# A change to a kernel

A Trainium2 kernel in Tile. Each change is traced through the code before it is run; then its result is given, and at the end why.

## The inputs

From the reference program:

~~~python
kernel_name = 'mk_gnn_resnorm_d1_gnn_r8_a28e6c'
def setup_inputs(seed: int=0):
    np.random.seed(seed)
    _w = jnp.asarray
    def _rec_inputs():
        import jax
        import jax.numpy as jnp
        _gk = jax.random.key(seed)
        x = -0.0005121 + 1.001 * jax.random.normal(jax.random.fold_in(_gk, 1), (6250, 64), jnp.float32)
        src = jax.random.randint(jax.random.fold_in(_gk, 2), (200000,), 0, 6250, jnp.int32)
        dst = jax.random.randint(jax.random.fold_in(_gk, 3), (200000,), 0, 6250, jnp.int32)
        _o = jnp.argsort(dst, stable=True)
        src = src[_o]
        dst = dst[_o]
        edge_attr_32 = 0.000196303 + 1.00016 * jax.random.normal(jax.random.fold_in(_gk, 11), (200000, 32), jnp.float32)
        edge_attr_9 = 1.05584e-05 + 1.00008 * jax.random.normal(jax.random.fold_in(_gk, 12), (200000, 9), jnp.float32)
        node_vec = 0.00452826 + 1.00397 * jax.random.normal(jax.random.fold_in(_gk, 14), (6250,), jnp.float32)
        return (x, src, dst, edge_attr_32, edge_attr_9, node_vec)
    x, src, dst, edge_attr_32, edge_attr_9, node_vec = _rec_inputs()
    def _L0_gnn_setup():
        import jax, jax.numpy as jnp
        import numpy as np
        N = 6250
        E = 100000
        F = 64
        M = 9
        D = 32
        H = 64
        AVG_DEG = E / N
        key = jax.random.key(seed)
        ks = jax.random.split(key, 14)
        features = jax.random.normal(ks[0], (N, F), jnp.float32)
        edge_index = jax.random.randint(ks[1], (2, E), 0, N)
        edge_attr = jax.random.normal(ks[2], (E, D), jnp.float32)
        edge_sh = jax.random.normal(ks[3], (E, M), jnp.float32)
        c_noise = jax.random.normal(ks[4], (N,), jnp.float32)
        W1 = jax.random.normal(ks[5], (D, H), jnp.float32) / np.sqrt(D)
        b1 = jnp.zeros((H,), jnp.float32)
        W2 = jax.random.normal(ks[6], (H, M), jnp.float32) / np.sqrt(H)
        b2 = jnp.zeros((M,), jnp.float32)
        W_tp = jax.random.normal(ks[7], (F, M, F), jnp.float32) / np.sqrt(F * M)
        Wn1 = jax.random.normal(ks[8], (1, H), jnp.float32)
        bn1 = jnp.zeros((H,), jnp.float32)
        Wn2 = jax.random.normal(ks[9], (H, 2 * F), jnp.float32) / np.sqrt(H)
        bn2 = jnp.zeros((2 * F,), jnp.float32)
        return dict(features=features, edge_index=edge_index, edge_attr=edge_attr, edge_sh=edge_sh, c_noise=c_noise, W1=W1, b1=b1, W2=W2, b2=b2, W_tp=W_tp, Wn1=Wn1, bn1=bn1, Wn2=Wn2, bn2=bn2)
    _L0_gnn_all = _L0_gnn_setup()
    _L0_gnn_in = {k: v for k, v in _L0_gnn_all.items() if k in ('W1', 'b1', 'W2', 'b2', 'W_tp', 'Wn1', 'bn1', 'Wn2', 'bn2')}
    del _L0_gnn_all
    return {'x': x, 'src': src, 'dst': dst, 'edge_attr_32': edge_attr_32, 'edge_attr_9': edge_attr_9, 'node_vec': node_vec, 'L0_gnn_W1': _L0_gnn_in['W1'], 'L0_gnn_b1': _L0_gnn_in['b1'], 'L0_gnn_W2': _L0_gnn_in['W2'], 'L0_gnn_b2': _L0_gnn_in['b2'], 'L0_gnn_W_tp': _L0_gnn_in['W_tp'], 'L0_gnn_Wn1': _L0_gnn_in['Wn1'], 'L0_gnn_bn1': _L0_gnn_in['bn1'], 'L0_gnn_Wn2': _L0_gnn_in['Wn2'], 'L0_gnn_bn2': _L0_gnn_in['bn2']}
~~~

## The kernel

This version passes the check below.

~~~python
from contextlib import ExitStack
import concourse.bass as bass
import concourse.tile as tile
from concourse import mybir
from concourse._compat import with_exitstack
F32 = mybir.dt.float32
I32 = mybir.dt.int32
BF16 = mybir.dt.bfloat16
AF = mybir.ActivationFunctionType
ALU = mybir.AluOpType
AX = mybir.AxisListType
P = 128
N, F, M, D, H, E = 6250, 64, 9, 32, 64, 200000
NJ = 49
NPAD = P * NJ
NT = (E + P - 1) // P
KB = 16
NBLK = (NT + KB - 1) // KB
W = 8
WM = W * M
ZT = 8
FB = 2
AHEAD = 6
LB = 2
Q = 3
J = 7
EPS = 1e-5
KH = 8
NROW = NPAD + P
NACC = 4
def rows(ap, n):
    return bass.AP(tensor=ap.tensor, offset=ap.offset, ap=[[0, n]] + [list(s) for s in ap.ap])
def lo_block(g):
    return (g - 1) // 2
def picked(g):
    return Q if g % 2 or g % 8 == 0 else Q - 1
def tiles(g):
    return min(KB, NT - g * KB)
@with_exitstack
def gnn_resnorm_kernel(ctx: ExitStack, tc: tile.TileContext, x, src, dst, dst_row, ea, sh, cn,
                       w1, b1, w2, b2, wtp, wn1, bn1, wn2, bn2, out):
    nc = tc.nc
    consts = ctx.enter_context(tc.tile_pool(name="consts", bufs=1))
    dram = ctx.enter_context(tc.tile_pool(name="dram", bufs=1, space=bass.MemoryType.DRAM))
    src_i = consts.tile([P, NBLK * KB], I32)
    dst_i = consts.tile([P, NBLK * KB], I32)
    w1bd = consts.tile([P, 2 * H], F32)
    b1c = consts.tile([P, 1], F32)
    w2bd = consts.tile([P, 2, M], F32)
    b2r = consts.tile([P, M], F32)
    wtc2 = consts.tile([P, 5, F], F32)
    flag_i = consts.tile([1, 1], I32)
    gam = consts.tile([P, NJ, F], F32)
    xb = consts.tile([P, NJ, F], F32)
    eps = consts.tile([P, 1], F32)
    with ExitStack() as fast:
        loads = fast.enter_context(tc.tile_pool(name="loads", bufs=3))
        work = fast.enter_context(tc.tile_pool(name="work", bufs=2))
        gath = fast.enter_context(tc.tile_pool(name="gath", bufs=AHEAD + 1))
        keep = fast.enter_context(tc.tile_pool(name="keep", bufs=1))
        psum = fast.enter_context(tc.tile_pool(name="psum", bufs=1, space=bass.MemoryType.PSUM))
        late = fast.enter_context(tc.tile_pool(name="late", bufs=2))
        hs, hs_dma = {}, {}
        def gather(g):
            hs[g] = gath.tile([P, KB, F], F32, tag="hs", name=f"hs{g}")
            hs_dma[g] = [nc.gpsimd.indirect_dma_start(
                out=hs[g][:, t - g * KB, :], out_offset=None, in_=x,
                in_offset=bass.IndirectOffsetOnAxis(ap=src_i[:, t:t + 1], axis=0))
                for t in range(g * KB, g * KB + tiles(g) - picked(g))]
        acc = keep.tile([P, NJ, F], F32)
        ident = keep.tile([P, P], F32)
        w2p = keep.tile([P, D], F32)
        b2c = keep.tile([P, 1], F32)
        xs = [keep.tile([P, J, J * F], BF16, name=f"xs{i}") for i in range(3)]
        wi = keep.tile([P, W], F32)
        nf = keep.tile([P, 2 * P], F32)
        lo = keep.tile([P, NBLK], F32)
        nk = keep.tile([P, J], F32)
        li = keep.tile([P, J], F32)
        ones2 = keep.tile([2, P], BF16)
        rel = keep.tile([P, NBLK * KB], F32)
        nid = keep.tile([P, NBLK], F32)
        first_f = keep.tile([KB, NBLK], F32)
        bad = keep.tile([P, 4], F32)
        ext = keep.tile([P, 4], F32)
        C = NBLK * Q
        jl = keep.tile([P, C], F32)
        kd = dram.tile([2, C, P], BF16, name="kd")
        cn_d = dram.tile([P, NJ], F32, name="cn_d")
        cn_v = cn_d.rearrange("p j -> (p j)")
        wn1c = keep.tile([H, 1], F32)
        bn1c = keep.tile([H, 1], F32)
        wn2a = keep.tile([H + 1, 2 * F], F32)
        ht = [keep.tile([H + 1, 4, P], F32, name=f"ht{k}") for k in range(2)]
        def setup_edges(temp):
            nc.vector.memset(w1bd, 0.0)
            nc.vector.memset(w2bd, 0.0)
            nc.sync.dma_start(src_i[:, 0:AHEAD * KB], src[:, 0:AHEAD * KB])
            for q in range(4):
                nc.sync.dma_start(w1bd[q * D:(q + 1) * D, (q % 2) * H:(q % 2 + 1) * H], w1)
            nc.sync.dma_start(src_i[:, AHEAD * KB:], src[:, AHEAD * KB:])
            row_i = temp.tile([1, NBLK * KB], I32)
            nc.scalar.dma_start(row_i, dst[0:1, :])
            first_i = temp.tile([NBLK, KB], I32)
            nc.scalar.dma_start(first_i, dst[0].rearrange("(g k) -> g k", k=KB))
            cn_j = temp.tile([NJ, P], F32)
            nc.scalar.dma_start(cn_j, cn)
            for s in range(2):
                nc.scalar.dma_start(b1c[s * H:(s + 1) * H, :], b1.unsqueeze(1))
            xk = gam.rearrange("p (h l) f -> p h (l f)", h=J)
            x_v = x.rearrange("(p h l) f -> p h (l f)", h=J, l=J)
            for h0, h1 in ((0, 2), (2, 4), (4, 7)):
                nc.scalar.dma_start(xk[:, h0:h1, :], x_v[:, h0:h1, :])
            load(0)
            for s in range(2):
                nc.sync.dma_start(w2bd[s * H:(s + 1) * H, s, :], w2)
            nc.sync.dma_start(dst_i, dst)
            nc.vector.memset(w2p, 0.0)
            nc.vector.memset(b2c, 0.0)
            for s in range(2):
                nc.sync.dma_start(w2p[s * H:(s + 1) * H, s * M:(s + 1) * M], w2)
                for c in range(4):
                    q = c * D + s * M
                    nc.sync.dma_start(b2c[q:q + M, :], b2.unsqueeze(1))
            nc.vector.memset(acc, 0.0)
            for k in range(2):
                nc.vector.memset(ht[k][H:H + 1], 1.0)
            lo_i = temp.tile([P, NBLK], I32)
            nc.gpsimd.iota(lo_i, pattern=[[P, NBLK // 2], [P, 2]], base=-P, channel_multiplier=0)
            n_i = temp.tile([P, 2 * P], I32)
            nc.gpsimd.iota(n_i, pattern=[[1, 2 * P]], base=0, channel_multiplier=0)
            sel_i = temp.tile([KB, P], I32)
            nc.gpsimd.iota(sel_i, pattern=[[1, P]], base=0, channel_multiplier=-W)
            p_i = temp.tile([P, 1], I32)
            nc.gpsimd.iota(p_i, pattern=[[1, 1]], base=0, channel_multiplier=1)
            nk_i = temp.tile([P, J], I32)
            nc.gpsimd.iota(nk_i, pattern=[[P, J]], base=0, channel_multiplier=1)
            for g in range(AHEAD):
                gather(g)
            one = temp.tile([1, 1], F32)
            nc.vector.memset(one, 0.0)
            one_o = temp.tile([1, 1], F32)
            nc.scalar.activation(one_o, one, AF.Silu)
            row_f = temp.tile([1, NBLK * KB], F32)
            nc.scalar.copy(row_f, row_i)
            first_t = temp.tile([NBLK, KB], F32)
            nc.scalar.copy(first_t, first_i)
            nc.vector.memset(ones2, 1.0)
            ones1 = temp.tile([1, P], F32)
            nc.vector.memset(ones1, 1.0)
            nc.vector.memset(eps, EPS)
            nc.vector.tensor_copy(nf, n_i)
            pf = temp.tile([P, 1], F32)
            nc.vector.tensor_copy(pf, p_i)
            nc.vector.tensor_scalar(ident, nf[:, 0:P], pf, None, op0=ALU.is_equal)
            nc.vector.tensor_copy(nk, nk_i)
            nc.vector.tensor_copy(wi, n_i[:, 0:W])
            nc.vector.tensor_copy(li, n_i[:, 0:J])
            s_f = temp.tile([P, NBLK, Q], F32)
            nc.vector.tensor_copy(s_f[:, 0:NBLK - 1, :],
                                  src_i.rearrange("p (g k) -> p g k", k=KB)[:, 0:NBLK - 1, KB - Q:])
            nc.vector.tensor_copy(s_f[:, NBLK - 1, :], src_i[:, NT - Q:NT])
            s_f = s_f.rearrange("p g k -> p (g k)")
            ti = [temp.tile([P, C], I32, name=f"ti{i}") for i in range(2)]
            kp = temp.tile([P, C], F32)
            kh = temp.tile([P, C], F32)
            rest = temp.tile([P, C], F32)
            nc.vector.tensor_scalar(ti[0], s_f, 2675.0, None, op0=ALU.mult)
            nc.vector.tensor_scalar(ti[0], ti[0], 17, None, op0=ALU.logical_shift_right)
            nc.vector.tensor_copy(kp, ti[0])
            nc.vector.scalar_tensor_tensor(rest, kp, -float(J * J), s_f, op0=ALU.mult, op1=ALU.add)
            nc.vector.tensor_scalar(ti[1], rest, 37.0, None, op0=ALU.mult)
            nc.vector.tensor_scalar(ti[1], ti[1], 8, None, op0=ALU.logical_shift_right)
            nc.vector.tensor_scalar(kh, ti[1], float(P), None, op0=ALU.mult)
            for c0 in range(0, C, P):
                n = min(P, C - c0)
                p_kt = psum.tile([P, 2, P], F32, tag=("s", "r", "s")[c0 // P], name=f"p_kt{c0}")
                for i, half in enumerate((kp, kh)):
                    nc.tensor.matmul(p_kt[0:n, i, :], half[:, c0:c0 + n], ident, start=True, stop=True)
                kt = temp.tile([P, 2, P], BF16, name=f"kt{c0}")
                nc.scalar.copy(kt[0:n], p_kt[0:n])
                nc.sync.dma_start(kd[:, c0:c0 + n, :].rearrange("i c e -> c i e"), kt[0:n])
            nc.vector.scalar_tensor_tensor(jl, kh, -float(J) / P, rest, op0=ALU.mult, op1=ALU.add)
            hidden(0)
            p_f = psum.tile([KB, NBLK], F32, tag="r", name="p_f")
            nc.tensor.matmul(p_f, first_t, ident[0:NBLK, 0:NBLK], start=True, stop=True)
            nc.scalar.copy(first_f, p_f)
            rel_v = rel.rearrange("p (a b c) -> p a b c", a=2, b=2)
            dst_v = dst_i.rearrange("p (a b c) -> p a b c", a=2, b=2)
            row_v = row_f.rearrange("p (a b c) -> p a b c", a=2, b=2)
            for a_ in range(2):
                p_b = psum.tile([P, 2, KB * P // 4], F32, tag="p1", name=f"p_b{a_}")
                for b_ in range(2):
                    nc.tensor.matmul(p_b[:, b_, 0:NBLK * KB // 4], ones1, row_v[:, a_, b_, :], start=True, stop=True)
                nc.vector.tensor_sub(rel_v[:, a_], dst_v[:, a_], p_b[:, :, 0:NBLK * KB // 4])
            nc.vector.memset(rel[:, NT:], 0.0)
            if E % P:
                nc.vector.memset(rel[E % P:, NT - 1:NT], 0.0)
            nc.vector.tensor_copy(lo, lo_i)
            sel_a = temp.tile([KB, P], F32)
            nc.vector.tensor_scalar(sel_a, sel_i, -0.5, None, op0=ALU.is_gt)
            sel = temp.tile([KB, P], F32)
            nc.vector.scalar_tensor_tensor(sel, sel_i, W - 0.5, sel_a, op0=ALU.is_lt, op1=ALU.mult)
            pw_i = temp.tile([P, 1], I32)
            nc.vector.tensor_scalar(pw_i, p_i, W - 1, None, op0=ALU.bitwise_and)
            pw = temp.tile([P, 1], F32)
            nc.vector.tensor_copy(pw, pw_i)
            p_nid = psum.tile([P, NBLK], F32, tag="s", name="p_nid")
            nc.tensor.matmul(p_nid, sel, first_f, start=True, stop=True)
            nc.vector.scalar_tensor_tensor(nid, p_nid, pw, lo, op0=ALU.add, op1=ALU.subtract)
            p_cn = psum.tile([P, NJ], F32, tag="r", name="p_cn")
            nc.tensor.matmul(p_cn, cn_j, ident[0:NJ, 0:NJ], start=True, stop=True)
            cn_s = temp.tile([P, NJ], F32)
            nc.scalar.copy(cn_s, p_cn)
            return cn_s
        def setup_nodes(cn_s):
            nc.sync.dma_start(b2r, rows(b2, P))
            for q in range(2):
                n = (M + 1 - q) // 2
                nc.sync.dma_start(wtc2[q * F:(q + 1) * F, 0:n, :], wtp[:, q:M:2, :])
            nc.sync.dma_start(cn_d, cn_s)
            nc.sync.dma_start(wn1c, wn1.rearrange("o h -> h o"))
            nc.sync.dma_start(bn1c, bn1.unsqueeze(1))
            nc.sync.dma_start(wn2a[0:H, :], wn2)
            nc.sync.dma_start(wn2a[H:H + 1, :], bn2.unsqueeze(0))
            gate_load(0)
            nc.sync.dma_start(xb, x.rearrange("(j p) f -> p j f", p=P))
        def split():
            px_ = {}
            def first(h):
                xh = gam[:, h * J:(h + 1) * J, :].rearrange("p l f -> p (l f)")
                px_[h] = psum.tile([P, J * F], F32, tag="pz", name=f"x{h}", bufs=2)
                nc.scalar.copy(px_[h], xh)
                nc.scalar.copy(xs[0][:, h], xh)
                nc.vector.tensor_sub(px_[h], px_[h], xs[0][:, h])
            def second(h):
                nc.scalar.copy(xs[1][:, h], px_[h])
                nc.vector.tensor_sub(xs[2][:, h], px_[h], xs[1][:, h])
            first(0)
            for h in range(J):
                if h + 1 < J:
                    first(h + 1)
                second(h)
                if h == J // 2:
                    keys(0, -1)
        def reach(k):
            if k < 2:
                nc.vector.tensor_reduce(ext[:, k:k + 1], rel, AX.X, (ALU.max, ALU.min)[k])
                return
            at = late.tile([KB, NBLK], F32, tag="at", name="at", bufs=1)
            nc.vector.tensor_sub(at, first_f, lo[0:KB])
            nc.vector.memset(bad, 0.0)
            for i, op in enumerate((ALU.max, ALU.min)):
                nc.vector.tensor_reduce(ext[0:KB, 2 + i:3 + i], at, AX.X, op)
            for i, (n, lim, op) in enumerate(((P, W - 0.5, ALU.is_gt), (P, -0.5, ALU.is_lt),
                                              (KB, 2 * P - W + 0.5, ALU.is_gt), (KB, -0.5, ALU.is_lt))):
                nc.vector.tensor_scalar(bad[0:n, i:i + 1], ext[0:n, i:i + 1], lim, None, op0=op)
            p_bad = psum.tile([1, 4], F32, tag="s", name="p_bad")
            nc.tensor.matmul(p_bad, nf[:, 1:2], bad, start=True, stop=True)
            n_bad = late.tile([1, 1], F32, tag="nb", name="n_bad", bufs=1)
            nc.vector.tensor_reduce(n_bad, p_bad, AX.X, ALU.add)
            nc.vector.tensor_copy(flag_i, n_bad)
        cb = {}
        def gate_load(j0):
            nj = min(4, NJ - j0)
            cb[j0] = loads.tile([H, 4, P], F32, tag="cb", name=f"cb{j0}", bufs=2)
            nc.sync.dma_start(cb[j0][:, :nj].rearrange("h j p -> h (j p)"), rows(cn_v[j0 * P:(j0 + nj) * P], H))
        def gate_hidden(j0):
            nj = min(4, NJ - j0)
            nc.scalar.activation(ht[j0 // 4 % 2][0:H, :nj], cb.pop(j0)[:, :nj], AF.Silu, bias=bn1c, scale=wn1c)
        def gate(j, pe):
            nc.tensor.matmul(pe, ht[j // 4 % 2][:, j % 4], wn2a, start=True, stop=True)
            nc.vector.tensor_scalar(gam[:, j, :], pe[:, 0:F], 1.0, 0.25, op0=ALU.add, op1=ALU.mult)
            nc.vector.tensor_add(xb[:, j, :], xb[:, j, :], pe[:, F:2 * F])
        out_v = out.rearrange("(j p) f -> p j f", p=P)
        def finish(j0, j1):
            finish_nodes(nc, late, eps, acc[:, j0:j1, :], gam[:, j0:j1, :], xb[:, j0:j1, :],
                         out_v[:, j0:j1, :], j0)
        ea_t, sh_t, oh_t, kr_t, st, a, zs = {}, {}, {}, {}, {}, {}, {}
        def load(g):
            n = min(LB, NBLK - g)
            e = loads.tile([P, LB, KB * P // 4], F32, tag="ea", name=f"ea{g}")
            nc.sync.dma_start(e[:, :n, :], ea[g:g + n].rearrange("g p c -> p g c"))
            s = loads.tile([P, LB, KB, M], F32, tag="sh", name=f"sh{g}")
            nc.sync.dma_start(s[:, :n].rearrange("p g k m -> p g (k m)"), sh[g:g + n].rearrange("g p c -> p g c"))
            for i in range(n):
                ea_t[g + i] = e[:, i, :]
                sh_t[g + i] = s[:, i]
        def near(g):
            n = min(LB, NBLK - g)
            o = loads.tile([P, LB * KB, W], F32, tag="oh", name=f"oh{g}")
            nc.vector.tensor_tensor(
                o[:, :n * KB, :], rel[:, g * KB:(g + n) * KB].unsqueeze(2).to_broadcast([P, n * KB, W]),
                wi[:, None, :].to_broadcast([P, n * KB, W]), op=ALU.is_equal)
            for i in range(n):
                oh_t[g + i] = o[:, i * KB:(i + 1) * KB, :]
        def load_keys(g):
            n = min(LB, NBLK - g)
            kr = late.tile([2, LB, Q, P], BF16, tag="kr", name=f"kr{g}")
            nc.sync.dma_start(kr[:, 0:n].rearrange("i g t e -> i (g t) e"), kd[:, g * Q:(g + n) * Q, :])
            for i in range(n):
                kr_t[g + i] = kr[:, i, Q - picked(g + i):, :]
        def hidden(g):
            e = ea_t.pop(g)
            p1 = psum.tile([P, 2, KB * P // 4], F32, tag="p1", name=f"p1_{g}")
            for i in range(2):
                nc.tensor.matmul(p1[:, i, :], w1bd[i * 64:(i + 1) * 64, :], e[i * 64:(i + 1) * 64, :],
                                 start=True, stop=True)
            st[g] = work.tile([P, 2, KB * P // 4], F32, tag="st", name=f"st{g}")
            nc.scalar.activation(st[g], p1, AF.Silu, bias=b1c)
        p2, p2s = {}, {}
        def second(g):
            s = st.pop(g)
            p2[g] = psum.tile([P, 2, 2 * P], F32, tag="s", name=f"p2_{g}")
            for c in range(KB // 4):
                nc.tensor.matmul(p2[g][c * D:(c + 1) * D, 0, :].rearrange("p (i e) -> p i e", i=2), w2p,
                                 s[:, :, c * P:(c + 1) * P], start=True, stop=True)
            p2s[g] = work.tile([P, 2 * P], F32, tag="p2s", name=f"p2s{g}")
            nc.scalar.activation(p2s[g], p2[g][:, 0, :], AF.Identity, bias=b2c)
        def weights(g):
            p, v = p2.pop(g), p2s.pop(g)
            for i in range(2):
                nc.tensor.matmul(p[:, 1, i * P:(i + 1) * P], v[:, i * P:(i + 1) * P], ident, start=True, stop=True)
            sw = p[:, 0, 0:KB * M].rearrange("p (t m) -> p t m", m=M)
            sh = sh_t.pop(g)
            for i in range(2):
                nc.vector.tensor_mul(
                    sw[:, 8 * i:8 * i + 8].rearrange("p (s c) m -> p s c m", s=2),
                    p[:, 1, i * P:(i + 1) * P].rearrange("p (c q) -> p c q", q=D)[:, :, 0:2 * M]
                    .rearrange("p c (s m) -> p s c m", s=2),
                    sh[:, 8 * i:8 * i + 8].rearrange("p (s c) m -> p s c m", s=2))
            a[g] = work.tile([P, KB, M, W], F32, tag="a", name=f"a{g}")
            nc.vector.tensor_mul(a[g], oh_t.pop(g)[:, :, None, :].to_broadcast([P, KB, M, W]),
                                 sw.unsqueeze(3).to_broadcast([P, KB, M, W]))
        hot_k = {}
        def keys(g, j):
            pk = psum.tile([P, Q + 1, P], F32, tag="r", name=f"pk{g}")
            q = picked(g)
            nc.tensor.matmul(pk[:, 0:q, :].rearrange("p t e -> p (t e)"), ones2,
                             kr_t.pop(g).rearrange("i t e -> i (t e)"), start=True, stop=True)
            if 0 <= j < NJ:
                gate(j, pk[:, Q, :])
            hot_k[g] = late.tile([P, Q, J, P], BF16, tag="hot_k", name=f"hot_k{g}")
            nc.vector.tensor_tensor(hot_k[g][:, 0:q], pk[:, 0:q].unsqueeze(2).to_broadcast([P, q, J, P]),
                                    nk[:, None, :, None].to_broadcast([P, q, J, P]), op=ALU.is_equal)
        def pick(g, t):
            q = picked(g)
            if t >= q:
                return
            px = psum.tile([P, J, F], F32, tag="px", name=f"px{g}_{t}", bufs=2)
            for h in range(J):
                for i in range(3):
                    nc.tensor.matmul(px.rearrange("p l f -> p (l f)"), hot_k[g][:, t, h, :],
                                     xs[i][:, h],
                                     start=(h == 0 and i == 0), stop=(h == J - 1 and i == 2))
            xm = late.tile([P, J, F], F32, tag="xm", name=f"xm{g}_{t}")
            c = (g + 1) * Q - q + t
            nc.vector.scalar_tensor_tensor(xm, li.unsqueeze(2).to_broadcast([P, J, F]), jl[:, c:c + 1], px,
                                           op0=ALU.is_equal, op1=ALU.mult)
            nc.vector.tensor_reduce(hs[g][:, tiles(g) - q + t, :], xm.rearrange("p l f -> p f l"), AX.X, ALU.add)
        def sums(g):
            z = zs[g] = work.tile([P, 5, KB, W], F32, tag="zs", name=f"zs{g}")
            if tiles(g) < KB:
                nc.vector.memset(z, 0.0)
            return z
        def windows(g):
            nk = tiles(g)
            hsg, ag = hs.pop(g), a.pop(g)
            z = zs[g] if g in zs else sums(g)
            for k0 in range(0, nk, ZT):
                n = min(ZT, nk - k0)
                pz = psum.tile([P, ZT // 2, M, W], F32, tag="pz", name=f"pz{g}_{k0}", bufs=2)
                for k in range(n):
                    v = k % 2
                    mm = nc.tensor.matmul(pz[v * F:(v + 1) * F, k // 2].rearrange("p m w -> p (m w)"),
                                          hsg[:, k0 + k, :], ag[:, k0 + k].rearrange("p m w -> p (m w)"),
                                          start=True, stop=True)
                    if k0 + k == 0:
                        for d in hs_dma.pop(g)[1:]:
                            tc.add_manual_dep(mm.ins, d.ins.name, mybir.DependencyInfo(
                                mybir.DependencyClass.Sync, mybir.DependencyReason.DATA), reason="rows of the group")
                for v in range(2):
                    for h in range(2):
                        nc.scalar.copy(
                            z[h * F:(h + 1) * F, 0:5 - h, k0 + v:k0 + n:2, :].rearrange("p m k w -> p k m w"),
                            pz[v * F:(v + 1) * F, 0:(n + 1 - v) // 2, h:M:2, :])
        r, hot = {}, {}
        def project(g):
            z = zs.pop(g)
            pr = psum.tile([P, F], F32, tag="r", name=f"pr{g}")
            for c in range(5):
                k = P if c < 4 else F
                nc.tensor.matmul(pr, z[0:k, c].rearrange("p k w -> p (k w)"), wtc2[0:k, c, :],
                                 start=(c == 0), stop=(c == 4))
            r[g] = work.tile([P, F], F32, tag="r", name=f"r{g}")
            nc.scalar.copy(r[g], pr)
            hot[g] = work.tile([P, 2 * P], F32, tag="c", name=f"c{g}")
            nc.vector.tensor_scalar(hot[g], nf, nid[:, g:g + 1], None, op0=ALU.is_equal)
        def place(g):
            c = hot.pop(g)
            kb = lo_block(g)
            js = [j for j in (0, 1) if 0 <= kb + j < NJ]
            pd = psum.tile([P, 2, F], F32, tag="s", name=f"pd{g}")
            rg = r.pop(g)
            for j in js:
                nc.tensor.matmul(pd[:, j, :], c[:, j * P:(j + 1) * P], rg, start=True, stop=True)
            b0, b1_ = kb + js[0], kb + js[-1] + 1
            nc.vector.tensor_add(acc[:, b0:b1_, :], acc[:, b0:b1_, :], pd[:, js[0]:js[-1] + 1, :])
        done = 0
        with tc.manual_schedule(), tc.tile_pool(name="temp", bufs=1) as temp:
            cn_s = setup_edges(temp)
            load_keys(0)
            near(0)
            setup_nodes(cn_s)
            split()
            second(0)
            weights(0)
            hidden(1)
            gate_hidden(0)
            for t in range(Q):
                pick(0, t)
            keys(1, -1)
            for i in range(NBLK):
                if i + AHEAD < NBLK:
                    gather(i + AHEAD)
                if i % LB == 0 and i + LB < NBLK:
                    load(i + LB)
                    near(i + LB)
                    load_keys(i + LB)
                if i % 4 == 2 and i + 2 < NJ:
                    gate_load(i + 2)
                if i > 0:
                    project(i - 1)
                if i > 1:
                    place(i - 2)
                if 3 <= i <= 5:
                    reach(i - 3)
                if i + 2 < NBLK:
                    hidden(i + 2)
                    keys(i + 2, i)
                if i + 1 < NBLK:
                    second(i + 1)
                    pick(i + 1, 0)
                if i < NBLK - 2:
                    windows(i)
                if i % 4 == 3 and i + 1 < NJ:
                    gate_hidden(i + 1)
                if i + 1 < NBLK:
                    weights(i + 1)
                if i == NBLK - 1:
                    place(i - 1)
                ready = max(lo_block(i if i == NBLK - 1 else i - 1), 0)
                while ready - done >= (FB if ready < NJ - 1 else 1):
                    finish(done, min(done + FB, ready))
                    done = min(done + FB, ready)
                if i + 1 < NBLK:
                    pick(i + 1, 1)
                    pick(i + 1, 2)
                if i >= NBLK - 2:
                    windows(i)
                if i == NBLK - 2:
                    sums(i + 1)
            project(NBLK - 1)
            place(NBLK - 1)
            finish(done, NJ)
    bad_n = nc.values_load(flag_i[0:1, 0:1], min_val=0, max_val=4 * P,
                           skip_runtime_bounds_check_because="a count of at most 4 P")
    with tc.If(bad_n > 0):
        general_path(tc, dram, x, dst_row, ea, sh, src_i, dst_i, w1bd, b1c, w2bd, b2r, wtc2,
                     gam, xb, eps, out)
def finish_nodes(nc, work, eps, y, gam, xb, out, tag):
    n = y.shape[1]
    nc.vector.tensor_mul(y, y, gam)
    nc.vector.tensor_add(y, y, xb)
    mean = work.tile([P, n], F32, tag="mean", name=f"mean{tag}")
    nc.vector.tensor_reduce(mean, y, AX.X, ALU.add)
    nc.vector.tensor_scalar(mean, mean, 1.0 / F, None, op0=ALU.mult)
    nc.vector.tensor_sub(y, y, mean.unsqueeze(2).to_broadcast([P, n, F]))
    sq = work.tile([P, n, F], F32, tag="sq", name=f"sq{tag}")
    nc.vector.tensor_mul(sq, y, y)
    var = work.tile([P, n], F32, tag="var", name=f"var{tag}")
    nc.vector.tensor_reduce(var, sq, AX.X, ALU.add)
    nc.scalar.activation(var, var, AF.Sqrt, bias=eps, scale=1.0 / F)
    nc.vector.reciprocal(var, var)
    o = work.tile([P, n, F], F32, tag="o", name=f"o{tag}")
    nc.vector.tensor_mul(o, y, var.unsqueeze(2).to_broadcast([P, n, F]))
    nc.sync.dma_start(out, o)
def general_path(tc, dram, x, dst_row, ea, sh, src_i, dst_i, w1bd, b1c, w2bd, b2r, wtc,
                 gam, xb, eps, out):
    nc = tc.nc
    with ExitStack() as ctx:
        loads = ctx.enter_context(tc.tile_pool(name="g_loads", bufs=2))
        work = ctx.enter_context(tc.tile_pool(name="g_work", bufs=1))
        keep = ctx.enter_context(tc.tile_pool(name="g_keep", bufs=1))
        psum = ctx.enter_context(tc.tile_pool(name="g_psum", bufs=1, space=bass.MemoryType.PSUM))
        jp = keep.tile([P, P], I32)
        nc.gpsimd.iota(jp, pattern=[[1, P]], base=0, channel_multiplier=-1)
        before = keep.tile([P, P], F32)
        nc.vector.tensor_scalar(before, jp, 0.0, None, op0=ALU.is_lt)
        spare_i = keep.tile([P, 1], I32)
        nc.gpsimd.iota(spare_i, pattern=[[1, 1]], base=NPAD, channel_multiplier=1)
        spare = keep.tile([P, 1], F32)
        nc.vector.tensor_copy(spare, spare_i)
        dst_f = keep.tile([P, NBLK * KB], F32)
        nc.vector.tensor_copy(dst_f, dst_i)
        to_spare = keep.tile([P, NBLK * KB], F32)
        nc.vector.tensor_scalar(to_spare, dst_f, -1.0, spare, op0=ALU.mult, op1=ALU.add)
        zero = work.tile([P, NROW * F // P], F32, tag="outer", name="zero")
        nc.vector.memset(zero, 0.0)
        acc = []
        for r in range(NACC):
            a = dram.tile([NROW, F], F32, name=f"acc{r}")
            nc.scalar.dma_start(a.rearrange("(p j) f -> p (j f)", p=P), zero)
            acc.append(a)
        for b in range(NBLK):
            c0 = b * KB
            nk = min(KB, NT - c0)
            ea_t = loads.tile([P, KB * P // 4], F32, tag="ea", name=f"g_ea{b}")
            nc.sync.dma_start(ea_t, ea[b])
            sh_t = loads.tile([P, KB, M], F32, tag="sh", name=f"g_sh{b}")
            nc.sync.dma_start(sh_t, sh[b].rearrange("p (k m) -> p k m", m=M))
            db = loads.tile([P, KB, P], I32, tag="db", name=f"g_db{b}", bufs=1)
            nc.sync.dma_start(db.rearrange("p k e -> p (k e)"), rows(dst_row[b], P))
            st = []
            for i in range(2):
                p1 = psum.tile([P, KB * P // 4], F32, tag="mlp1", name=f"g_p1_{b}_{i}")
                nc.tensor.matmul(p1, w1bd[i * 64:(i + 1) * 64, :], ea_t[i * 64:(i + 1) * 64, :],
                                 start=True, stop=True)
                s = work.tile([P, KB * P // 4], F32, tag=f"st{i}", name=f"g_st{b}_{i}")
                nc.scalar.activation(s, p1, AF.Silu, bias=b1c)
                st.append(s)
            p2 = psum.tile([P, KB, M], F32, tag="mlp2", name=f"g_p2_{b}")
            for i in range(2):
                for c in range(KB // 4):
                    nc.tensor.matmul(p2.rearrange("p (i s c) m -> p i s c m", i=2, s=2)[:, i, :, c, :],
                                     st[i][:, c * P:(c + 1) * P], w2bd,
                                     start=True, stop=True)
            sw = work.tile([P, KB, M], F32, tag="sw", name=f"g_sw{b}")
            nc.vector.tensor_add(sw, p2, b2r[:, None, :].to_broadcast([P, KB, M]))
            nc.vector.tensor_mul(sw, sw, sh_t)
            same = work.tile([P, KB, P], F32, tag="same", name=f"g_same{b}")
            nc.vector.tensor_tensor(same, db, dst_i[:, c0:c0 + KB].unsqueeze(2).to_broadcast([P, KB, P]),
                                    op=ALU.is_equal)
            earlier = work.tile([P, KB, P], F32, tag="earlier", name=f"g_earlier{b}")
            nc.vector.tensor_mul(earlier, same, before[:, None, :].to_broadcast([P, KB, P]))
            cnt = work.tile([P, KB], F32, tag="cnt", name=f"g_cnt{b}")
            nc.vector.tensor_reduce(cnt, earlier, AX.X, ALU.max)
            off = work.tile([P, KB], F32, tag="off", name=f"g_off{b}")
            nc.vector.tensor_mul(off, cnt, to_spare[:, c0:c0 + KB])
            row = work.tile([P, KB], I32, tag="row", name=f"g_row{b}", bufs=2)
            nc.vector.tensor_add(row, off, dst_f[:, c0:c0 + KB])
            for h0 in range(0, nk, KH):
                i = (c0 + h0) // KH
                kh = min(KH, nk - h0)
                hsi = loads.tile([P, KH, F], F32, tag="hs", name=f"g_hs{i}")
                for k in range(kh):
                    t = c0 + h0 + k
                    nc.gpsimd.indirect_dma_start(
                        out=hsi[:, k, :], out_offset=None, in_=x,
                        in_offset=bass.IndirectOffsetOnAxis(ap=src_i[:, t:t + 1], axis=0))
                u = work.tile([P, KH, M, F], F32, tag="outer", name=f"g_u{i}")
                for k in range(0, kh, 4):
                    n = min(4, kh - k)
                    nc.vector.tensor_mul(
                        u[:, k:k + n],
                        hsi[:, k:k + n, None, :].to_broadcast([P, n, M, F]),
                        sw[:, h0 + k:h0 + k + n, :].unsqueeze(3).to_broadcast([P, n, M, F]))
                pm = psum.tile([P, KH, F], F32, tag="pm", name=f"g_pm{i}", bufs=2)
                for k in range(kh):
                    pz = psum.tile([P, 8, P], F32, tag="pz", name=f"g_pz{i}_{k}", bufs=2)
                    for c in range(4):
                        nc.tensor.matmul(pz[:, c, :], u[:, k, 2 * c:2 * c + 2, :], same[:, h0 + k, :],
                                         start=True, stop=True)
                    nc.tensor.matmul(pz[0:F, 4, :], u[:, k, M - 1, :], same[:, h0 + k, :],
                                     start=True, stop=True)
                    z = work.tile([P, 5, P], F32, tag="z", name=f"g_z{i}_{k}", bufs=2)
                    nc.scalar.copy(z[:, 0:4, :], pz[:, 0:4, :])
                    nc.vector.tensor_copy(z[0:F, 4, :], pz[0:F, 4, :])
                    for c in range(4):
                        nc.tensor.matmul(pm[:, k, :], z[:, c, :], wtc[:, c, :], start=(c == 0), stop=False)
                    nc.tensor.matmul(pm[:, k, :], z[0:F, 4, :], wtc[0:F, 4, :], start=False, stop=True)
                msg = work.tile([P, KH, F], F32, tag="msg", name=f"g_msg{i}", bufs=2)
                nc.scalar.copy(msg[:, :kh, :], pm[:, :kh, :])
                for k in range(kh):
                    nc.gpsimd.indirect_dma_start(
                        out=acc[k % NACC], in_=msg[:, k, :], in_offset=None,
                        out_offset=bass.IndirectOffsetOnAxis(ap=row[:, h0 + k:h0 + k + 1], axis=0),
                        compute_op=ALU.add)
        JC = 7
        out_v = out.rearrange("(j p) f -> p j f", p=P)
        acc_v = [a[0:NPAD, :].rearrange("(j p) f -> p j f", p=P) for a in acc]
        for j0 in range(0, NJ, JC):
            js = slice(j0, j0 + JC)
            a = [work.tile([P, JC, F], F32, tag=f"a{r}", name=f"g_a{r}_{j0}") for r in range(NACC)]
            for r in range(NACC):
                (nc.sync if r % 2 == 0 else nc.scalar).dma_start(a[r], acc_v[r][:, js, :])
            nc.vector.tensor_add(a[0], a[0], a[1])
            nc.vector.tensor_add(a[2], a[2], a[3])
            nc.vector.tensor_add(a[0], a[0], a[2])
            finish_nodes(nc, work, eps, a[0], gam[:, js, :], xb[:, js, :], out_v[:, js, :], f"g{j0}")
_INS = ['x', 'src', 'dst', 'dst_row', 'ea', 'sh', 'cn', 'w1', 'b1', 'w2', 'b2', 'wtp',
        'wn1', 'bn1', 'wn2', 'bn2']
def kernel(x, src, dst, edge_attr_32, edge_attr_9, node_vec, L0_gnn_W1, L0_gnn_b1, L0_gnn_W2,
           L0_gnn_b2, L0_gnn_W_tp, L0_gnn_Wn1, L0_gnn_bn1, L0_gnn_Wn2, L0_gnn_bn2):
    import numpy as np
    import concourse.bacc as bacc
    from concourse.bass_utils import run_bass_kernel_spmd as run
    def padded(a, n, fill=0):
        a = np.asarray(a)
        p = np.full((n,) + a.shape[1:], fill, a.dtype)
        p[:a.shape[0]] = a
        return p
    ne = NBLK * KB * P
    dst_p = padded(dst, ne, N)
    lay = {
        'x': padded(x, NPAD),
        'src': padded(src, ne).reshape(-1, P).T,
        'dst': dst_p.reshape(-1, P).T,
        'dst_row': dst_p.reshape(NBLK, KB * P),
        'ea': padded(edge_attr_32, ne).reshape(NBLK, 4, KB * P // 4, D).transpose(0, 1, 3, 2)
              .reshape(NBLK, 4 * D, KB * P // 4),
        'sh': padded(edge_attr_9, ne).reshape(NBLK, KB, P, M).transpose(0, 2, 1, 3)
              .reshape(NBLK, P, KB * M),
        'cn': padded(node_vec, NPAD).reshape(P, NJ).T,
        'w1': L0_gnn_W1, 'b1': L0_gnn_b1, 'w2': L0_gnn_W2, 'b2': L0_gnn_b2, 'wtp': L0_gnn_W_tp,
        'wn1': L0_gnn_Wn1, 'bn1': L0_gnn_bn1, 'wn2': L0_gnn_Wn2, 'bn2': L0_gnn_bn2,
    }
    nc = bacc.Bacc("TRN2", target_bir_lowering=False, num_devices=1)
    arrays, args = {}, []
    for name in _INS:
        a = np.ascontiguousarray(lay[name])
        arrays[f"in_{name}_dram"] = a
        args.append(nc.dram_tensor(f"in_{name}_dram", a.shape, mybir.dt.from_np(a.dtype),
                                   kind="ExternalInput").ap())
    args.append(nc.dram_tensor("out_dram", (NPAD, F), F32, kind="ExternalOutput").ap())
    with tile.TileContext(nc) as tc:
        gnn_resnorm_kernel(tc, *args)
    r = run(nc, [arrays], core_ids=[0])
    return r.results[0]["out_dram"][:N]
~~~

## The check

Each version is built for the chip and then run in the instruction-level simulator with its race detector on. The run must end, and the outputs must be finite and agree with the reference within bounds. A version can fail by a data race, a semaphore race, a deadlock, NaN or inf, wrong values, a read of memory that it has not written, or a refusal by the build. The simulator fills memory that was never written with NaN and refuses most reads of bytes that still belong to an earlier tile. Tile gives a tile its slot at its first write; tiles of one tag take their slots in the order in which the code first writes them, while other ready work may be reordered; a deadlock over slots is found when the kernel is built. The race detector takes semaphore waits and drains, with what follows from them, as order. Queue order serves between TensorE's matmuls and transposes, except in the row-tile case below; on another engine it does not order a compute instruction's write after an earlier compute instruction's read, whatever the distance. It also counts as data races, when nothing orders them, two engines on one PSUM bank and 32-partition quadrant, reads included; two matmuls from different row tiles of one tiling mode into one bank and quadrant; and two Pool instructions in which different Q7 cores both read or both write the same 16 partitions, the cores being counted from each operand's start partition. A wait on an engine's compute instruction covers its earlier compute instructions. Most reads of SBUF or PSUM bytes last written under another tensor's name are refused, padding included.

## Change 1, to the kernel above

~~~diff
--- before.py
+++ after.py
@@ -24,6 +24,8 @@
 LB = 2
 Q = 3
 J = 7
+SPG = range(7, NBLK, 6)
+SPR = 22
 EPS = 1e-5
 KH = 8
 NROW = NPAD + P
@@ -66,7 +68,17 @@
             hs_dma[g] = [nc.gpsimd.indirect_dma_start(
                 out=hs[g][:, t - g * KB, :], out_offset=None, in_=x,
                 in_offset=bass.IndirectOffsetOnAxis(ap=src_i[:, t:t + 1], axis=0))
-                for t in range(g * KB, g * KB + tiles(g) - picked(g))]
+                for t in range(g * KB + (g in SPG), g * KB + tiles(g) - picked(g))]
+        src_r = keep.tile([len(SPG), P], I32)
+        def load_rows(g, e0):
+            for e in range(e0, min(e0 + SPR, P), 8):
+                n = min(8, min(e0 + SPR, P) - e)
+                _, vs = nc.values_load_multi_w_load_instructions(
+                    src_r[SPG.index(g):SPG.index(g) + 1, e:e + n], engines=[mybir.EngineType.SP],
+                    min_val=0, max_val=NPAD - 1,
+                    skip_runtime_bounds_check_because="src is below N, as for the gathers")
+                for k in range(n):
+                    nc.sync.dma_start(hs[g][e + k:e + k + 1, 0, :], x[bass.ds(vs[k], 1), :])
         acc = keep.tile([P, NJ, F], F32)
         ident = keep.tile([P, P], F32)
         w2p = keep.tile([P, D], F32)
@@ -92,9 +104,9 @@
         bn1c = keep.tile([H, 1], F32)
         wn2a = keep.tile([H + 1, 2 * F], F32)
         ht = [keep.tile([H + 1, 4, P], F32, name=f"ht{k}") for k in range(2)]
-        def setup_edges(temp):
-            nc.vector.memset(w1bd, 0.0)
-            nc.vector.memset(w2bd, 0.0)
+        def setup(temp):
+            for t in (w1bd, w2bd, w2p, b2c):
+                nc.vector.memset(t, 0.0)
             nc.sync.dma_start(src_i[:, 0:AHEAD * KB], src[:, 0:AHEAD * KB])
             for q in range(4):
                 nc.sync.dma_start(w1bd[q * D:(q + 1) * D, (q % 2) * H:(q % 2 + 1) * H], w1)
@@ -113,18 +125,8 @@
                 nc.scalar.dma_start(xk[:, h0:h1, :], x_v[:, h0:h1, :])
             load(0)
             for s in range(2):
-                nc.sync.dma_start(w2bd[s * H:(s + 1) * H, s, :], w2)
+                nc.sync.dma_start(w2p[s * H:(s + 1) * H, s * M:(s + 1) * M], w2)
             nc.sync.dma_start(dst_i, dst)
-            nc.vector.memset(w2p, 0.0)
-            nc.vector.memset(b2c, 0.0)
-            for s in range(2):
-                nc.sync.dma_start(w2p[s * H:(s + 1) * H, s * M:(s + 1) * M], w2)
-                for c in range(4):
-                    q = c * D + s * M
-                    nc.sync.dma_start(b2c[q:q + M, :], b2.unsqueeze(1))
-            nc.vector.memset(acc, 0.0)
-            for k in range(2):
-                nc.vector.memset(ht[k][H:H + 1], 1.0)
             lo_i = temp.tile([P, NBLK], I32)
             nc.gpsimd.iota(lo_i, pattern=[[P, NBLK // 2], [P, 2]], base=-P, channel_multiplier=0)
             n_i = temp.tile([P, 2 * P], I32)
@@ -145,14 +147,17 @@
             nc.scalar.copy(row_f, row_i)
             first_t = temp.tile([NBLK, KB], F32)
             nc.scalar.copy(first_t, first_i)
+            nc.vector.tensor_copy(nf, n_i)
+            pf = temp.tile([P, 1], F32)
+            nc.vector.tensor_copy(pf, p_i)
+            nc.vector.tensor_scalar(ident, nf[:, 0:P], pf, None, op0=ALU.is_equal)
+            nc.vector.memset(acc, 0.0)
+            for k in range(2):
+                nc.vector.memset(ht[k][H:H + 1], 1.0)
             nc.vector.memset(ones2, 1.0)
             ones1 = temp.tile([1, P], F32)
             nc.vector.memset(ones1, 1.0)
             nc.vector.memset(eps, EPS)
-            nc.vector.tensor_copy(nf, n_i)
-            pf = temp.tile([P, 1], F32)
-            nc.vector.tensor_copy(pf, p_i)
-            nc.vector.tensor_scalar(ident, nf[:, 0:P], pf, None, op0=ALU.is_equal)
             nc.vector.tensor_copy(nk, nk_i)
             nc.vector.tensor_copy(wi, n_i[:, 0:W])
             nc.vector.tensor_copy(li, n_i[:, 0:J])
@@ -182,67 +187,93 @@
                 nc.sync.dma_start(kd[:, c0:c0 + n, :].rearrange("i c e -> c i e"), kt[0:n])
             nc.vector.scalar_tensor_tensor(jl, kh, -float(J) / P, rest, op0=ALU.mult, op1=ALU.add)
             hidden(0)
-            p_f = psum.tile([KB, NBLK], F32, tag="r", name="p_f")
-            nc.tensor.matmul(p_f, first_t, ident[0:NBLK, 0:NBLK], start=True, stop=True)
-            nc.scalar.copy(first_f, p_f)
+            load_keys(0)
+            for c in range(KB // 4):
+                for s in range(2):
+                    q = c * D + s * M
+                    nc.sync.dma_start(b2c[q:q + M, :], b2.unsqueeze(1))
             rel_v = rel.rearrange("p (a b c) -> p a b c", a=2, b=2)
             dst_v = dst_i.rearrange("p (a b c) -> p a b c", a=2, b=2)
             row_v = row_f.rearrange("p (a b c) -> p a b c", a=2, b=2)
-            for a_ in range(2):
+            def base(a_):
                 p_b = psum.tile([P, 2, KB * P // 4], F32, tag="p1", name=f"p_b{a_}")
                 for b_ in range(2):
                     nc.tensor.matmul(p_b[:, b_, 0:NBLK * KB // 4], ones1, row_v[:, a_, b_, :], start=True, stop=True)
                 nc.vector.tensor_sub(rel_v[:, a_], dst_v[:, a_], p_b[:, :, 0:NBLK * KB // 4])
-            nc.vector.memset(rel[:, NT:], 0.0)
-            if E % P:
-                nc.vector.memset(rel[E % P:, NT - 1:NT], 0.0)
-            nc.vector.tensor_copy(lo, lo_i)
-            sel_a = temp.tile([KB, P], F32)
-            nc.vector.tensor_scalar(sel_a, sel_i, -0.5, None, op0=ALU.is_gt)
-            sel = temp.tile([KB, P], F32)
-            nc.vector.scalar_tensor_tensor(sel, sel_i, W - 0.5, sel_a, op0=ALU.is_lt, op1=ALU.mult)
-            pw_i = temp.tile([P, 1], I32)
-            nc.vector.tensor_scalar(pw_i, p_i, W - 1, None, op0=ALU.bitwise_and)
-            pw = temp.tile([P, 1], F32)
-            nc.vector.tensor_copy(pw, pw_i)
-            p_nid = psum.tile([P, NBLK], F32, tag="s", name="p_nid")
-            nc.tensor.matmul(p_nid, sel, first_f, start=True, stop=True)
-            nc.vector.scalar_tensor_tensor(nid, p_nid, pw, lo, op0=ALU.add, op1=ALU.subtract)
-            p_cn = psum.tile([P, NJ], F32, tag="r", name="p_cn")
-            nc.tensor.matmul(p_cn, cn_j, ident[0:NJ, 0:NJ], start=True, stop=True)
-            cn_s = temp.tile([P, NJ], F32)
-            nc.scalar.copy(cn_s, p_cn)
-            return cn_s
-        def setup_nodes(cn_s):
-            nc.sync.dma_start(b2r, rows(b2, P))
-            for q in range(2):
-                n = (M + 1 - q) // 2
-                nc.sync.dma_start(wtc2[q * F:(q + 1) * F, 0:n, :], wtp[:, q:M:2, :])
-            nc.sync.dma_start(cn_d, cn_s)
-            nc.sync.dma_start(wn1c, wn1.rearrange("o h -> h o"))
-            nc.sync.dma_start(bn1c, bn1.unsqueeze(1))
-            nc.sync.dma_start(wn2a[0:H, :], wn2)
-            nc.sync.dma_start(wn2a[H:H + 1, :], bn2.unsqueeze(0))
-            gate_load(0)
-            nc.sync.dma_start(xb, x.rearrange("(j p) f -> p j f", p=P))
-        def split():
+            def ids():
+                nc.vector.tensor_copy(lo, lo_i)
+                sel_a = temp.tile([KB, P], F32)
+                nc.vector.tensor_scalar(sel_a, sel_i, -0.5, None, op0=ALU.is_gt)
+                sel = temp.tile([KB, P], F32)
+                nc.vector.scalar_tensor_tensor(sel, sel_i, W - 0.5, sel_a, op0=ALU.is_lt, op1=ALU.mult)
+                pw_i = temp.tile([P, 1], I32)
+                nc.vector.tensor_scalar(pw_i, p_i, W - 1, None, op0=ALU.bitwise_and)
+                pw = temp.tile([P, 1], F32)
+                nc.vector.tensor_copy(pw, pw_i)
+                p_nid = psum.tile([P, NBLK], F32, tag="s", name="p_nid")
+                nc.tensor.matmul(p_nid, sel, first_f, start=True, stop=True)
+                nc.vector.scalar_tensor_tensor(nid, p_nid, pw, lo, op0=ALU.add, op1=ALU.subtract)
+            def between(h):
+                if h == 0:
+                    p_f = psum.tile([KB, NBLK], F32, tag="s", name="p_f")
+                    nc.tensor.matmul(p_f, first_t, ident[0:NBLK, 0:NBLK], start=True, stop=True)
+                    nc.scalar.copy(first_f, p_f)
+                elif h == 1:
+                    keys(0, -1)
+                elif h == 2:
+                    base(0)
+                elif h == 3:
+                    p_cn = psum.tile([P, NJ], F32, tag="s", name="p_cn")
+                    nc.tensor.matmul(p_cn, cn_j, ident[0:NJ, 0:NJ], start=True, stop=True)
+                    cn_s = temp.tile([P, NJ], F32)
+                    nc.scalar.copy(cn_s, p_cn)
+                    nc.sync.dma_start(cn_d, cn_s)
+                    nc.sync.dma_start(wn1c, wn1.rearrange("o h -> h o"))
+                    nc.sync.dma_start(bn1c, bn1.unsqueeze(1))
+                    gate_load(0)
+                    nc.sync.dma_start(wn2a[0:H, :], wn2)
+                    nc.sync.dma_start(wn2a[H:H + 1, :], bn2.unsqueeze(0))
+                    for q in range(2):
+                        n = (M + 1 - q) // 2
+                        nc.sync.dma_start(wtc2[q * F:(q + 1) * F, 0:n, :], wtp[:, q:M:2, :])
+                    with nc.allow_non_contiguous_dma(reason="2048 words, once"):
+                        nc.sync.dma_start(src_r, src[:, SPG[0] * KB:NBLK * KB:6 * KB].rearrange("p g -> g p"))
+                    nc.sync.dma_start(xb, x.rearrange("(j p) f -> p j f", p=P))
+                    for s in range(2):
+                        nc.sync.dma_start(w2bd[s * H:(s + 1) * H, s, :], w2)
+                    nc.sync.dma_start(b2r, rows(b2, P))
+                elif h == 4:
+                    base(1)
+                    nc.vector.memset(rel[:, NT:], 0.0)
+                    if E % P:
+                        nc.vector.memset(rel[E % P:, NT - 1:NT], 0.0)
+                elif h == 5:
+                    near(0)
+                else:
+                    ids()
             px_ = {}
             def first(h):
                 xh = gam[:, h * J:(h + 1) * J, :].rearrange("p l f -> p (l f)")
-                px_[h] = psum.tile([P, J * F], F32, tag="pz", name=f"x{h}", bufs=2)
+                px_[h] = psum.tile([P, J * F], F32, tag="px" if h in (2, 3) else "pz", name=f"x{h}", bufs=2)
                 nc.scalar.copy(px_[h], xh)
                 nc.scalar.copy(xs[0][:, h], xh)
                 nc.vector.tensor_sub(px_[h], px_[h], xs[0][:, h])
-            def second(h):
+            first(0)
+            first(1)
+            for h in range(J):
                 nc.scalar.copy(xs[1][:, h], px_[h])
                 nc.vector.tensor_sub(xs[2][:, h], px_[h], xs[1][:, h])
-            first(0)
-            for h in range(J):
-                if h + 1 < J:
-                    first(h + 1)
-                second(h)
-                if h == J // 2:
-                    keys(0, -1)
+                if h + 2 < J:
+                    first(h + 2)
+                between(h)
+            pick(0, 0)
+            second(0)
+            hidden(1)
+            pick(0, 1)
+            weights(0)
+            gate_hidden(0)
+            pick(0, 2)
+            keys(1, -1)
         def reach(k):
             if k < 2:
                 nc.vector.tensor_reduce(ext[:, k:k + 1], rel, AX.X, (ALU.max, ALU.min)[k])
@@ -376,7 +407,7 @@
                                           hsg[:, k0 + k, :], ag[:, k0 + k].rearrange("p m w -> p (m w)"),
                                           start=True, stop=True)
                     if k0 + k == 0:
-                        for d in hs_dma.pop(g)[1:]:
+                        for d in hs_dma.pop(g)[(g not in SPG):]:
                             tc.add_manual_dep(mm.ins, d.ins.name, mybir.DependencyInfo(
                                 mybir.DependencyClass.Sync, mybir.DependencyReason.DATA), reason="rows of the group")
                 for v in range(2):
@@ -408,18 +439,7 @@
             nc.vector.tensor_add(acc[:, b0:b1_, :], acc[:, b0:b1_, :], pd[:, js[0]:js[-1] + 1, :])
         done = 0
         with tc.manual_schedule(), tc.tile_pool(name="temp", bufs=1) as temp:
-            cn_s = setup_edges(temp)
-            load_keys(0)
-            near(0)
-            setup_nodes(cn_s)
-            split()
-            second(0)
-            weights(0)
-            hidden(1)
-            gate_hidden(0)
-            for t in range(Q):
-                pick(0, t)
-            keys(1, -1)
+            setup(temp)
             for i in range(NBLK):
                 if i + AHEAD < NBLK:
                     gather(i + AHEAD)
@@ -429,6 +449,9 @@
                     load_keys(i + LB)
                 if i % 4 == 2 and i + 2 < NJ:
                     gate_load(i + 2)
+                for g in SPG:
+                    if 0 < g - i <= AHEAD:
+                        load_rows(g, (AHEAD - g + i) * SPR)
                 if i > 0:
                     project(i - 1)
                 if i > 1:
~~~

### Trace

1. Hunks in order.
 - Constants: `SPG = range(7, NBLK, 6)`, `SPR = 22`.
 - `gather`: skips tile 0 of SPG groups. New SBUF tile `src_r` in `keep`; new `load_rows`, with SP register loads and one-row SP DMAs into `hs[g][:, 0, :]`.
 - `setup`: memsets of `w2p` and `b2c` move up, `w2bd` loads move down, `acc`, `ht` and `ident` are reordered.
 - `load_keys(0)` and the `b2c` loads move after the `kd` writes.
 - `base`, `ids` and `between` interleave with the split. `p_f` and `p_cn` go from tag "r" to "s"; `x2` and `x3` go to tag "px".
 - `src_r` gets its DMA; `pick`, `second`, `hidden` and `weights` for the first groups are interleaved.
 - `windows`: the slice of manual dependencies changes.
 - Main loop: calls `setup(temp)` and `load_rows`.

2. Constants. NT = ceil(200000/128) = 1563 and NBLK = 98. SPG is 7, 13, ..., 97, which is 16 groups. Group 97 is the short one, with `tiles(97)` = 1563 - 1552 = 11 and `picked(97)` = 3. Its gathers cover t = 1553..1559, its picks write tiles 8..10, and `load_rows` fills tile 0. Every tile from 0 to 10 has a writer.

3. Does `src_r` hold the right indices? `src[:, SPG[0] * KB:NBLK * KB:6 * KB]` takes columns 112, 208, ..., 1552, which is 16 columns. Row `SPG.index(g)` is column 16g, the column the skipped gather would have used. The destination [16, 128] matches "g p". It costs 2048 one-word descriptors, 128 per engine if spread over 16, far below the Trainium skill's limit of 65,535 per engine. Partitions 0..15 are all written before any register load reads them, and the DMA is coded in `between(3)`, before the loop.

4. Do six calls cover 128 rows? For g=7, i=1 gives e0=0 and batches of 8, 8, 6 (rows 0..21). i=4 gives e0=66, rows 66..87. i=6 gives e0=110, rows 110..127 in batches of 8, 8, 2, cut by `min(e0 + SPR, P)`. At i=0, g-i=7 fails the test. With spacing 6 exactly one group is active for each i from 1 to 96. For g=97 the calls are at i=91..96. Coverage is complete.

5. Is `hs[g]` alive at each call? At i=g-6 `gather(i + AHEAD)` creates it and first writes it earlier in the same iteration; `windows(g)` pops it at i=g. With seven slots, hs7 takes the slot of hs0, whose matmuls are in `windows(0)` at i=0. The release lies earlier in the code, so an SP wait there points backward. For g=97 the predecessor is hs90, read at i=90, before i=91. No slot cycle.

6. What orders the row DMAs before the matmul reading `hsg[:, k0 + k, :]` at k=0? Those 128 writes are accesses to the same tile, so the tracked read-after-write covers them. `hs_dma.pop(g)[(g not in SPG):]` becomes `[0:]` for SPG, so every gather stays a manual dependency; elsewhere it is `[1:]`, as before, the omitted first being tile 0. Several row DMAs are in flight together, and the Trainium skill warns that a partial count on a shared semaphore proves nothing. Here the semaphore values are generated by the scheduler rather than written in the code, so no printed wait falls short.

7. Are the row DMAs legal? Source `x[bass.ds(vs[k], 1), :]` is one 256-byte row of a 6272-row tensor, the index declared 0..6271. Destination is one partition, 64 fp32. SP is a hardware-descriptor issuer; source and destination have one dtype, and nothing is transposed or accumulated. Eight values are loaded at a time and used at once on the same sequencer. The body of `values_load_multi_w_load_instructions` is not printed, and its register allocation is not judged.

8. SBUF space, with 512 more bytes. In bytes per partition, 32-byte padded: consts 39,680; loads 22,912; work 27,136; gath 28,672; keep 46,848 + 512 = 47,360; late 20,032; temp 25,760. The sum is 211,552. The Trainium skill gives about 208 KiB usable, 212,992. About 1,300 bytes remain; tight, but it fits by this count.

9. PSUM banks. s 1, r 1, p1 2, pz 2 and px 2 make 8. Tag "px" tiles are [P, 448] fp32, 1792 bytes, so `x2` and `x3` fit a bank. `p_f` is 392 bytes and `p_cn` 196. No new tag.

10. Slot order in the split. x0 and x1 take both pz slots, x2 and x3 both px slots. x4 is first written after the reads of x0, x5 after x1, x6 after x4, since the copy and subtract of h precede `first(h + 2)`. `pick(0, 0)` reuses the slot of x2 and `pick(0, 1)` that of x3, both read. On "s": p_kt0, p_kt256, p_f, p_cn, p_nid, p2_0, each read before the next is written. Between `second(0)` and `weights(0)` come `hidden(1)` and `pick(0, 1)`, on p1 and px. On "r": p_kt128, pk0, pk1. On p1: p1_0, p_b0, p_b1, p1_1. All backward; no cycle.

11. Moved reads. `load_keys(0)` follows all three `kd` writes. `keys(0, -1)` at h=1 has `ones2`, `nk` and `kr`. `near(0)` at h=5 follows `base(0)`, `base(1)` and the `rel` tail memsets. `ids` at h=6 reads `first_f`, written at h=0. `pick(0, 0)` comes after all `xs` parts and after `jl` and `li`. `gate_load(0)` follows the `cn_d` write; `gate_hidden(0)` follows `wn1c` and `bn1c`. `p_kt` and `p_f` use `ident`, now built earlier. `gam` still holds x until the last `first(6)`; the first gate write is at loop i=0.

12. Could a name resolve wrongly? The local `second` is gone from the split, so `second(0)` in `setup` is the group function, defined before the call. `first` is local; `near`, `keys`, `pick` and the rest exist when `setup(temp)` runs.

13. Moved initialisation. `b2c` and `w2p` are zeroed before their DMAs, and `b2c` gets the same eight 9-row pieces. `w2bd` is read only in `general_path`, after its two loads. `ht` row H is set before any `gate`. Values are unchanged.

14. Weighing. No certain fault was met. The riskiest new access is the matmul on tile 0 of `hs[g]`, fed by 128 single-row DMAs; it closes on the `load_rows` coverage of step 4 and the tracked write to the same tile. Remaining doubts are the SBUF margin of about 1,300 bytes and the unseen register helper. The forecast is that the version passes.

Verdict before the run: it passes the check (chance of passing: 83 in 100).

### Result

The version passed the check. It also gave the right result on a Trainium2 chip.

## Why change 1 passed

A near version deadlocked:

~~~text
DeadlockException: Deadlock detected!
Tile p_nid_601 (needed by I-602, InstMatmult from kernel.py::214) is waiting for a slot of tag 's' of pool 'psum' (bufs=1); all of that tag's slots are held by p2_0_580.
Tile hs7_843 (needed by I-897, InstDMACopy from kernel.py::81) is waiting for a slot of tag 'hs' of pool 'gath' (bufs=7); all of that tag's slots are held by hs0_159, hs1_199, hs2_239, hs3_282, hs4_322, hs5_365, hs6_665.
If the tiles on a line above must be live at the same time, raise bufs= for their tag or give some of them another tag.
  line 658, in kernel: with tile.TileContext(nc) as tc:
~~~

From that version to this one:

~~~diff
--- before.py
+++ after.py
@@ -250,4 +250,6 @@
                 elif h == 5:
                     near(0)
+                else:
+                    ids()
             px_ = {}
             def first(h):
@@ -268,5 +270,4 @@
             second(0)
             hidden(1)
-            ids()
             pick(0, 1)
             weights(0)
~~~

The place where the near version broke is tag "s" of the `psum` pool, which has one slot. `second(0)` first writes `p2_0` there, and `weights(0)` makes the last use of it; any other "s" tile first written between the two waits for a release that lies further on in the code. In this version `ids()` stands in the `else:` of `between`, so at h=6 `p_nid` is written and read by the `nid` operation before `pick(0, 0)` and `second(0)`. The code order on "s" is then `p_kt0`, `p_kt256`, `p_f`, `p_cn`, `p_nid`, `p2_0`, each read before the next is written.

The near version called `ids()` after `hidden(1)`, between `second(0)` and `weights(0)`. Its message says so: `p_nid_601`, needed by the matmul I-602, waits for "s", held by `p2_0_580`. Releasing `p2_0` needs `weights(0)`, whose matmuls come after that matmul under `tc.manual_schedule()`. That is the cycle.

The `hs7_843` line is likely a consequence: `hs0` is freed only by `windows(0)`, which lies behind the stalled matmul. The rule comes from the message and from the stated order of first writes within a tag.

The trace in hindsight. Step 10 decided it: it lists the "s" tiles in order and notes that only `hidden(1)` and `pick(0, 1)`, "on p1 and px", stand between `second(0)` and `weights(0)`, exactly where the near version had `ids()`. Step 14 nevertheless named the row DMAs as the riskiest access and left the slot order out of its ranking. The SBUF sum recounts to 211,552 bytes, about 1,300 below the limit of about 208 KiB. The pass settles for this version the two doubts of step 14, that margin and the register helper. Steps 6 and 7 rested partly on generated semaphores and an unprinted helper body. The chip result was reported separately from the simulator pass.

To carry over. When setup work is interleaved under a manual schedule, list for each one-slot PSUM tag the first write and last use of every tile in code order, and check that no other tile of that tag is first written between the two, as `p_nid` was between `second(0)` and `weights(0)`.
